# A change to a kernel

A Trainium2 kernel in raw Bass. Each change is traced through the code before it is run; then its result is given, and at the end why.

## The inputs

From the reference program:

~~~python
kernel_name = 'mk_lm_tower_d1_tok_ids2048_r4_6b1248'
_drawn_inputs = setup_inputs
def setup_inputs(seed: int=0):
    np.random.seed(seed)
    _w = jnp.asarray
    def _rec_inputs():
        import jax
        import jax.numpy as jnp
        _rk = jax.random.key(seed)
        x = jax.random.randint(jax.random.fold_in(_rk, 1), (4, 1024), 0, 168, jnp.int32)
        return x
    x = _rec_inputs()
    def _L0_tok_setup():
        import jax, jax.numpy as jnp
        import numpy as np
        NUM_SLOTS = 168
        NUM_CATS = 512
        BATCH, SEQ = (128, 200)
        key = jax.random.key(seed)
        k1, k2 = jax.random.split(key)
        inputs_hour = jax.random.randint(k1, (BATCH, SEQ), 0, NUM_SLOTS)
        catid_time_matrix = jax.random.normal(k2, (NUM_SLOTS, NUM_CATS), dtype=jnp.float32)
        return {'inputs_hour': inputs_hour, 'catid_time_matrix': catid_time_matrix}
    _L0_tok_all = _L0_tok_setup()
    _L0_tok_in = {k: v for k, v in _L0_tok_all.items() if k in ('catid_time_matrix',)}
    del _L0_tok_all
    def _L0_attn_setup():
        import jax, jax.numpy as jnp
        import numpy as np
        import math
        NUM_HEADS = 16
        key = jax.random.key(seed)
        ks = jax.random.split(key, 5)
        B, S, D = (2, 512, 512)
        scale = 1.0 / math.sqrt(D)
        return {'x': jax.random.normal(ks[0], (B, S, D), dtype=jnp.float32), 'Wq': jax.random.normal(ks[1], (D, D), dtype=jnp.float32) * scale, 'Wk': jax.random.normal(ks[2], (D, D), dtype=jnp.float32) * scale, 'Wv': jax.random.normal(ks[3], (D, D), dtype=jnp.float32) * scale, 'Wp': jax.random.normal(ks[4], (D, D), dtype=jnp.float32) * scale}
    _L0_attn_all = _L0_attn_setup()
    _L0_attn_in = {k: v for k, v in _L0_attn_all.items() if k in ('Wq', 'Wk', 'Wv', 'Wp')}
    del _L0_attn_all
    def _L0_ffn_setup():
        import jax, jax.numpy as jnp
        import numpy as np
        B, S, D_IN, D_OUT = (4, 512, 512, 512)
        EPS = 1e-10
        key = jax.random.key(seed)
        kx, kw, kb = jax.random.split(key, 3)
        x = jax.random.normal(kx, (B, S, D_IN), dtype=jnp.float32)
        weight = jax.random.normal(kw, (D_OUT, D_IN), dtype=jnp.float32) * 0.02
        bias = jax.random.normal(kb, (D_OUT,), dtype=jnp.float32) * 0.02
        return {'x': x, 'weight': weight, 'bias': bias}
    _L0_ffn_all = _L0_ffn_setup()
    _L0_ffn_in = {k: v for k, v in _L0_ffn_all.items() if k in ('weight', 'bias')}
    del _L0_ffn_all
    return {'x': x, 'L0_tok_catid_time_matrix': _L0_tok_in['catid_time_matrix'], 'L0_attn_Wq': _L0_attn_in['Wq'], 'L0_attn_Wk': _L0_attn_in['Wk'], 'L0_attn_Wv': _L0_attn_in['Wv'], 'L0_attn_Wp': _L0_attn_in['Wp'], 'L0_ffn_weight': _L0_ffn_in['weight'], 'L0_ffn_bias': _L0_ffn_in['bias']}
def setup_inputs(seed=0):
    import zlib
    import numpy as np
    out = dict(_drawn_inputs(seed))
    spreads = {}
    factors = {}
    for name, (base, spread) in spreads.items():
        noise = np.random.default_rng([zlib.crc32(name.encode()), seed]).standard_normal(out[name].shape)
        drawn = base * np.exp(spread * noise) if base else spread * noise
        out[name] = jnp.asarray(drawn.astype(out[name].dtype))
    for name, factor in factors.items():
        out[name] = (out[name] * factor).astype(out[name].dtype)
    return out
~~~

## The kernel

This version passes the check below. Parts that the changes do not touch are left out, as marked.

~~~python
from contextlib import ExitStack
import concourse.bass as bass
from concourse import mybir
ALU = mybir.AluOpType
ACT = mybir.ActivationFunctionType
AX = mybir.AxisListType
F32 = mybir.dt.float32
F16 = mybir.dt.float16
BF16 = mybir.dt.bfloat16
I32 = mybir.dt.int32
U32 = mybir.dt.uint32
ABSMAX = bass.bass_isa.ReduceOp.absmax
RADD = bass.bass_isa.ReduceOp.add
P = 128
LN_EPS = 1e-5
QUANT_EPS = 1e-10
NEG = -1e30
EXPONENT = 0x7F800000
X_SCALE = 1024.0
def lm_tower_kernel(nc, ids, table, wq_t, wk_t, wv_t, wp_t, wf_t, bias, out, probs_dram):
    B, S = ids.shape
    T, D = table.shape
    H = 16
    HD = D // H
    TB = T - P
    NT = B * S // P
    TPB = S // P
    PAIRS = NT // 2
    KC = D // P
    HG = 3
    NG = -(-H // HG)
    SLOTS = 2 * NG
    UH = 4
    GU = H // UH
# ... lines 35 to 37 left out
    LW, LT, LA = 1, 3, 4
    O_AT = (LA + NG - 1, LA + NG + 1)
    OT_AT = O_AT[1] + 1
    OL_AT = OT_AT + 1
    H_AT = {OL_AT + 1: range(0, 6), OL_AT + 2: range(6, 12)}
    N_AT = OL_AT + 3
    ST_AT = N_AT + 1
    XN_AT = ST_AT + 1
    XT_AT = XN_AT + 1
    XL_AT = XT_AT + 1
    Y_AT = {XL_AT + 1: range(0, 2), XL_AT + 2: range(2, 8)}
    B_AT = XL_AT + 1
    OUT_AT = XL_AT + 3
    BY_DVE = (5,)
    WP_AT, WF_AT = (0, 6), (0, 8)
    MASK_AT = ((1, 0), (1, 2), (2, 0))
    COUNTS_AHEAD = 12
    G_AT = (7, 10, 11, 11)
    PEELED = 3
    INV_SQRT = float(HD) ** -0.5
    ctx = ExitStack()
    with ctx:
        def sb(name, shape, dt):
            return ctx.enter_context(nc.sbuf_tensor(name, shape, dt))
        def sem(name):
            return ctx.enter_context(nc.semaphore(name))
        def pb(name):
            return ctx.enter_context(nc.psum_tensor(name, [P, 512], F32))
        tbl = sb("tbl", [P, 2, D], F32)
        wq = sb("wq", [P, KC, D], F32)
        wk = sb("wk", [P, KC, D], F32)
        wv = sb("wv", [P, KC, D], F32)
        wp = sb("wp", [P, KC, D], F32)
# ... lines 71 to 91 left out
        amax = sb("amax", [P, 4, 2], F32)
# ... lines 93 to 97 left out
        up = sb("up", [P, 4], F32)
# ... lines 99 to 103 left out
        khi = sb("khi", [P, KC, T], F16)
        klo = sb("klo", [P, KC, T], F16)
        kstack = sb("kstack", [P, H, T], F16)
        v_a = sb("v_a", [P, H, V1], F32)
        v_b = sb("v_b", [TB, H, V1], F32)
        v_rest = sb("v_rest", [HG * TB, NG, HG * V1], F32)
        wp_s = wq
        packed = ids_row[:].bitcast(F16).rearrange("p (w c n) -> p w c n", w=4, c=KC)
        wp_hi, wp_lo, wneg, wtern = (packed[:, i] for i in range(4))
        wabs = sb("wabs", [P, 1], F32)
        wsum = sb("wsum", [P, 1], F32)
        thr = sb("thr", [P, 4], F32)
        oh_row = sb("oh_row", [P, 2, B * S], F16)
# ... lines 117 to 121 left out
        NW, NWT = 3, 3
# ... lines 123 to 126 left out
        W = sb("W", [P, NW, HG, T], F32)
        WC = sb("WC", [P, NW, HG * T], F32)
        WT = sb("WT", [P, NWT, 4, P], F32)
# ... lines 130 to 133 left out
        o_hi, o_lo, x_hi, x_lo = (parts[:, i] for i in range(4))
# ... lines 135 to 144 left out
        sc = [pb("sc0"), pb("sc1")]
        ring = [pb("ring0"), pb("ring1")]
        av = [pb("av0"), pb("av1")]
        tl = [pb("tl0"), pb("tl1")]
        s_tbl, s_ids_row, s_ids_col, s_bias = sem("tbl_in"), sem("ids_row_in"), sem("ids_col_in"), sem("bias_in")
        s_wq, s_wk, s_wv, s_wp, s_wf = (sem(f"w{n}_in") for n in "qkvpf")
        s_const, s_zero, s_nmax, s_exp0, s_rsum = (sem(n) for n in ("const_set", "zero_set", "nmax_set", "exp0_done", "rsum_set"))
        s_probs, s_pdram, s_st0, s_var0, s_rstd0, s_lnt = (sem(n) for n in ("probs_set", "probs_stored", "st0_set", "var0_set", "rstd0_set", "lnt_set"))
        s_lntt_ps, s_lntt, s_q_ps, s_k_ps, s_v_ps = (sem(n) for n in ("lntT_psum", "lntT_set", "q_psum", "k_psum", "v_psum"))
        s_amax, s_gmax, s_kmax, s_up, s_downs, s_down = (sem(n) for n in ("amax_set", "gmax_set", "kmax_set", "up_set", "downs_set", "down_set"))
        s_qs, s_qhi, s_qlo = (sem(n) for n in ("qs_set", "qhi_set", "qlo_set"))
        s_ks, s_khi, s_klo, s_kst = (sem(n) for n in ("ks_set", "khi_set", "klo_set", "kstack_in"))
        s_va, s_vb, s_vrest = (sem(n) for n in ("va_set", "vb_set", "vrest_in"))
        s_wps, s_wphi, s_wplo = (sem(n) for n in ("wps_set", "wphi_set", "wplo_set"))
        s_wabs, s_wsum, s_thr, s_wneg, s_wtern = (sem(n) for n in ("wabs_set", "wsum_set", "thr_set", "wneg_set", "wtern_set"))
        s_ohrow, s_ohcol, s_ohsum, s_cnt_ps, s_cnt, s_mask = (sem(n) for n in ("ohrow_set", "ohcol_set", "ohsum_set", "count_psum", "count_set", "mask_set"))
        s_ring_in, s_ring_out = sem("ring_filled"), sem("ring_evacuated")
        s_score, s_nb, s_e = (sem(n) for n in ("scores_ready", "shift_ready", "exp_ready"))
        s_wpool, s_wdve = sem("weighted_by_pool"), sem("weighted_by_dve")
        s_q4 = [sem(f"q4_in{u}") for u in range(GU)]
        s_av, s_now, s_mnow = sem("attended"), sem("count_now_set"), sem("mask_now_set")
        s_rden, s_o, s_ot, s_ohi, s_olo = (sem(n) for n in ("rden_set", "o_ready", "oT_psum", "ohi_ready", "olo_ready"))
        s_h, s_h2, s_st, s_mv, s_vs, s_rstd, s_h2b = (sem(n) for n in ("h_psum", "h2_ready", "stats_ready", "meanvar_ready", "varscaled", "rstd_ready", "h2b_ready"))
        s_xn, s_xt, s_xhi, s_xlo, s_y, s_out = (sem(n) for n in ("xn_ready", "xT_psum", "xhi_ready", "xlo_ready", "y_psum", "out_ready"))
# ... lines 169 to 171 left out
        ids_flat = ids.rearrange("b s -> (b s)")
        def known(p):
            return p.__class__ is int
        def group_behind(p, j, lag):
            back = (j - lag) // SLOTS
            q, jj = p + back, (j - lag) % SLOTS
            if known(p) and not 0 <= q < PAIRS:
                return None
            return q, jj
        def tile_behind(p, j, at):
            if (j - at) % NG:
                return None
            d = (j - at) // NG
            q, s = p + d // 2, d % 2
            if known(p) and not 0 <= q < PAIRS:
                return None
            return q, s
        def gkey(p, j, more=0):
            return p * SLOTS + (j + more)
        def nkey(p, s, more=0):
            return p * 2 + (s + more)
        def wait(eng, s, value):
            if not known(value) or value > 0:
                eng.wait_ge(s, value)
        assert all(G_AT[u] > NG + (UH * u + UH - 1) // HG - 1 for u in range(GU))
        def units_after(j):
            return [u for u in range(GU) if G_AT[u] == j]
        def by_dve(jj):
            return jj % NG in BY_DVE
        DVE_SLOTS = [jj for jj in range(SLOTS) if by_dve(jj)]
        POOL_SLOTS = [jj for jj in range(SLOTS) if not by_dve(jj)]
        def wait_weighted(eng, q, jj):
            if by_dve(jj):
                eng.wait_ge(s_wdve, (q * len(DVE_SLOTS) + (DVE_SLOTS.index(jj) + 1)) * 2)
            else:
                eng.wait_ge(s_wpool, (q * len(POOL_SLOTS) + (POOL_SLOTS.index(jj) + 1)) * 2)
# ... lines 208 to 211 left out
        PER_PAIR = len(uses)
        def ring_index(p, kind, i):
            if known(p) and p < 0:
                return i
            at = uses.index((kind, i))
            if known(p) and p >= PAIRS - 1:
                lost = (GU if p == PAIRS else 0) + sum(k == "g" for k, _ in uses[:at]) * (p == PAIRS - 1)
                return GU - LT + PER_PAIR * p + at - lost
            return p * PER_PAIR + (GU - LT + at)
        def ring_bank(kind, i):
            return (GU - LT + uses.index((kind, i))) % 2
        def ring_of_group(p, j):
            return ring_index(p + (j + LT) // SLOTS, "t", (j + LT) % SLOTS)
        assert PER_PAIR % 2 == 0
        def bank_at(p, kind, i):
            if known(p):
                return ring[ring_index(p, kind, i) % 2]
            return ring[ring_bank(kind, i)]
        def weight(eng, ops, q, jj, c, done):
            n = len(heads[jj % NG])
            eng.wait_ge(s_e, gkey(q, jj, 1))
            if not known(q) or gkey(q, jj) >= NW:
                eng.wait_ge(s_ring_in, ring_of_group(q + (jj - NW) // SLOTS, (jj - NW) % SLOTS) + 1)
            w = W[:, jj % NW, 0:n, :]
            wide = WC[:, jj % NW, 0:n * P].rearrange("p (a t) -> p a t", a=n)
            rest = WC[:, jj % NW, n * P:n * T].rearrange("p (a t) -> p a t", a=n)
            ops.tensor_tensor(wide, w[:, :, 0:P], c[:, :, 0:P].to_broadcast([P, n, P]), ALU.mult).then_inc(done, 1)
            ops.tensor_tensor(rest, w[:, :, P:T], c[:, :, P:T].to_broadcast([P, n, TB]), ALU.mult).then_inc(done, 1)
        block = ctx.enter_context(nc.Block())
        @block.sync
        def _(sp):
            sp.dma_start(tbl[:, 0, :], table[0:P, :]).then_inc(s_tbl, 16)
            sp.dma_start(tbl[0:TB, 1, :], table[P:T, :]).then_inc(s_tbl, 16)
            sp.dma_start(ids_col[:], ids_flat.rearrange("(n p) -> p n", p=P), allow_slow_non_contiguous=True).then_inc(s_ids_col, 16)
            sp.dma_start(wk[:], wk_t.rearrange("(c p) n -> p c n", p=P)).then_inc(s_wk, 16)
            sp.dma_start(ids_row[:], ids_flat.rearrange("(a n) -> a n", a=1).to_broadcast([P, B * S])).then_inc(s_ids_row, 16)
            sp.dma_start(wq[:], wq_t.rearrange("(c p) n -> p c n", p=P)).then_inc(s_wq, 16)
            sp.dma_start(wv[:], wv_t.rearrange("(c p) n -> p c n", p=P)).then_inc(s_wv, 16)
            sp.wait_ge(s_probs, 2)
            sp.dma_start(probs_rows[0:P, :], probs[:, 0, :]).then_inc(s_pdram, 16)
            sp.dma_start(probs_rows[P:T, :], probs[0:TB, 1, :]).then_inc(s_pdram, 16)
            sp.dma_start(wp[:], wp_t.rearrange("(c p) n -> p c n", p=P)).then_inc(s_wp, 16)
            sp.dma_start(wf[:], wf_t.rearrange("(c p) n -> p c n", p=P)).then_inc(s_wf, 16)
            sp.dma_start(bias_b[:], bias.rearrange("(a d) -> a d", a=1).to_broadcast([P, D])).then_inc(s_bias, 16)
            sp.wait_ge(s_khi, 1)
            for r in (0, 1):
                for a in range(4):
                    sp.dma_start(kstack[HD * r:HD * r + HD, a::4, :], khi[HD * a:HD * a + HD, :, :]).then_inc(s_kst, 16)
            sp.wait_ge(s_klo, 1)
            for r in (2, 3):
                for a in range(4):
                    sp.dma_start(kstack[HD * r:HD * r + HD, a::4, :], klo[HD * a:HD * a + HD, :, :]).then_inc(s_kst, 16)
            sp.wait_ge(s_vb, 2)
            sp.wait_ge(s_zero, 2)
            for a in range(HG):
                n = len(range(a, H, HG))
                sp.dma_start(v_rest[TB * a:TB * a + TB, 0:n, V1 * a:V1 * a + V1], v_b[:, a::HG, :]).then_inc(s_vrest, 16)
            def spread(p, u):
                for odd in range(2):
                    for half in range(2):
                        sp.dma_start(q4[64 * half:64 * half + 64, UH * u + odd:UH * u + UH:2, :],
                                     qx[64 * odd:64 * odd + 64, u, :, :]).then_inc(s_q4[u], 16)
            for u in range(GU):
                sp.wait_ge(s_ring_out, u + 1)
                spread(0, u)
            def body(p):
                for j in range(SLOTS):
                    if not known(p) or p < PAIRS - 1:
                        for u in units_after(j):
                            sp.wait_ge(s_ring_out, ring_index(p, "g", u) + 1)
                            spread(p, u)
                    if (t := tile_behind(p, j, OUT_AT)) is not None:
                        q, s = t
                        sp.wait_ge(s_out, nkey(q, s, 1))
                        sp.dma_start(out_rows[bass.ds(q * (2 * P) + s * P, P), :], y[:, s, :]).then_inc(s_store[s], 16)
            for p in range(PEELED):
                body(p)
            with sp.Fori(PEELED, PAIRS - 1) as p:
                body(p)
            body(PAIRS - 1)
            body(PAIRS)
            body(PAIRS + 1)
            for s in range(2):
                sp.wait_ge(s_store[s], 16 * PAIRS)
        @block.gpsimd
        def _(pool):
# ... lines 298 to 302 left out
            nc.gpsimd.memset(ident16[:], 0.0).then_inc(s_const, 1)
            nc.gpsimd.memset(tri[:], 1.0).then_inc(s_const, 1)
            nc.gpsimd.memset(neg_half[:], -0.5).then_inc(s_const, 1)
            pool.wait_ge(s_const, 6)
            nc.gpsimd.affine_select(out=ident[:], in_=ident[:], compare_op=ALU.not_equal, fill=1.0, base=0,
                                    pattern=[[-1, P]], channel_multiplier=1).then_inc(s_const, 1)
            nc.gpsimd.affine_select(out=ident16[:], in_=ident16[:], compare_op=ALU.not_equal, fill=1.0, base=0,
                                    pattern=[[-1, P]], channel_multiplier=1).then_inc(s_const, 1)
            nc.gpsimd.affine_select(out=tri[:], in_=tri[:], compare_op=ALU.is_ge, fill=0.0, base=0,
                                    pattern=[[1, P]], channel_multiplier=-1).then_inc(s_const, 1)
            nc.gpsimd.memset(ones16[:], 1.0).then_inc(s_const, 1)
            nc.gpsimd.memset(amax[:], 0.0).then_inc(s_zero, 1)
            nc.gpsimd.memset(v_rest[:], 0.0).then_inc(s_zero, 1)
            nc.gpsimd.memset(qstack[:, 1], 0.0).then_inc(s_zero, 1)
            pool.wait_ge(s_var0, 2)
            nc.gpsimd.tensor_tensor(rstd0[:, 0:1], var0[:, 0:1], neg_half[:, 0:1], ALU.pow).then_inc(s_rstd0, 1)
            nc.gpsimd.tensor_tensor(rstd0[0:TB, 1:2], var0[0:TB, 1:2], neg_half[0:TB, 0:1], ALU.pow).then_inc(s_rstd0, 1)
            pool.wait_ge(s_ids_col, 16)
            def fetch_ids(q, s):
                nc.gpsimd.tensor_copy(prow_id[:, s:s + 1], ids_col[:, bass.ds(q * 2 + s, 1)]).then_inc(s_pid, 1)
            def fetch(s):
                nc.gpsimd.indirect_dma_start(
                    prow[:, s, :], None, probs_rows[:, :],
                    bass.IndirectOffsetOnAxis(prow_id[:, s:s + 1].bitcast(U32), 0)).then_inc(s_prow[s], 16)
            for s in range(2):
                fetch_ids(0, s)
            pool.wait_ge(s_pdram, 32)
            pool.wait_ge(s_pid, 2)
            for s in range(2):
                fetch(s)
            for i, (w0, w1) in enumerate(((0, 2), (2, 4))):
                pool.wait_ge(s_amax, (4, 7)[i])
                nc.gpsimd.partition_all_reduce(gmax[:, w0:w1, :].rearrange("p a b -> p (a b)"),
                                               amax[:, w0:w1, :].rearrange("p a b -> p (a b)"), P, ABSMAX).then_inc(s_gmax, 1)
            pool.wait_ge(s_wabs, 1)
            nc.gpsimd.partition_all_reduce(wsum[:], wabs[:], P, RADD).then_inc(s_wsum, 1)
            pool.wait_ge(s_cnt, NT)
            pool.wait_ge(s_bias, 16)
            def body(p):
                for j in range(SLOTS):
                    if (t := group_behind(p, j, LW)) is not None and not by_dve(j - LW):
                        q, jj = t
                        if jj % NG == 0:
                            pool.wait_ge(s_now, nkey(q, jj // NG, 1))
                        weight(pool, nc.gpsimd, q, jj, count_now[:, jj // NG:jj // NG + 1, :], s_wpool)
                    if (t := tile_behind(p, j, ST_AT)) is not None:
                        q, s = t
                        pool.wait_ge(s_vs, nkey(q, s, 1))
                        wait(pool, s_xn, nkey(q, s, -1))
                        nc.gpsimd.tensor_tensor(rstd[:, s:s + 1], vs[:, s:s + 1], neg_half[:, 0:1],
                                                ALU.pow).then_inc(s_rstd, 1)
                    if (t := tile_behind(p, j, B_AT)) is not None:
                        q, s = t
                        more = not known(q) or q < PAIRS - 1
                        pool.wait_ge(s_h2, nkey(q, s, 1))
                        if more:
                            fetch_ids(q + 1, s)
                        wait(pool, s_out, nkey(q, s, -1))
                        if more:
                            pool.wait_ge(s_pid, nkey(q, s, 3))
                        nc.gpsimd.tensor_tensor(h2b[:, s, :], h2[:, s, :], bias_b[:], ALU.add).then_inc(s_h2b, 1)
                        if more:
                            fetch(s)
# ... lines 366 to 373 left out
        def _(act):
            for c, n in ((0, P), (1, TB)):
                act.wait_ge(s_nmax, c + 1)
                nc.scalar.activation(probs[0:n, c, :], tbl[0:n, c, :], ACT.Exp, bias=nmax[0:n, c:c + 1],
                                     accum_out=esum[0:n, c:c + 1]).then_inc(s_exp0, 1)
            for half in range(2):
                act.wait_ge(s_lntt_ps, half + 1)
                nc.scalar.copy(lnt_t[:, 2 * half:2 * half + 2, :],
                               tl[half][:, 0:2 * T].rearrange("p (c t) -> p c t", t=T)).then_inc(s_lntt, 1)
            def evacuate_counts(e):
                act.wait_ge(s_cnt_ps, e + 1)
                for b in range(2):
                    nc.scalar.copy(count[:, (2 * (e % 2) + b) * TPB + e // 2, :],
                                   tl[e % 2][:, b * T:b * T + T]).then_inc(s_cnt, 1)
            for e in range(COUNTS_AHEAD):
                evacuate_counts(e)
            act.wait_ge(s_zero, 3)
            for kc, n in ((0, P), (1, TB)):
                act.wait_ge(s_qs, kc + 1)
                src = qs[0:n, kc, :].rearrange("p (h d) -> p h d", h=H)
                nc.scalar.copy(qstack[0:n, kc, :, 0, :], src).then_inc(s_qhi, 1)
            act.wait_ge(s_ks, 2)
            nc.scalar.copy(khi[:], ks[:]).then_inc(s_khi, 1)
            for e in range(COUNTS_AHEAD, 2 * TPB):
                evacuate_counts(e)
            def evacuate_gather(u, bank):
                nc.scalar.copy(qx[:, u, :, :], bank[:].rearrange("p (v i) -> p v i", v=2)).then_inc(s_ring_out, 1)
            for u in range(GU):
                act.wait_ge(s_ring_in, u + 1)
                evacuate_gather(u, ring[u % 2])
            act.wait_ge(s_wf, 16)
            nc.scalar.activation(ids_row[:, 0:KC * D].bitcast(F32), wf[:].rearrange("p c n -> p (c n)"), ACT.Abs,
                                 accum_out=wabs[:]).then_inc(s_wabs, 1)
            def body(p):
                for j in range(SLOTS):
                    if (t := group_behind(p, j, LT)) is not None:
                        q, jj = t
                        act.wait_ge(s_ring_in, ring_index(p, "t", j) + 1)
                        wait(act, s_av, gkey(q, jj, 1 - NWT))
                        used = (HG + 1 if len(heads[jj % NG]) == HG else 2) * P
                        nc.scalar.copy(WT[:, jj % NWT, 0:used // P, :], bank_at(p, "t", j)[:, 0:used].rearrange(
                            "p (a i) -> p a i", i=P)).then_inc(s_ring_out, 1)
                    if not known(p) or p < PAIRS - 1:
                        for u in units_after(j):
                            act.wait_ge(s_ring_in, ring_index(p, "g", u) + 1)
                            act.wait_ge(s_q4[u], p * 64 + 64)
                            evacuate_gather(u, bank_at(p, "g", u))
                    if group_behind(p, j, 0) is not None:
                        n = len(heads[j % NG])
                        act.wait_ge(s_nb, gkey(p, j, 1))
                        if not known(p) or gkey(p, j) >= NW:
                            wait_weighted(act, p + (j - NW) // SLOTS, (j - NW) % SLOTS)
                        for a in range(n):
                            ex = nc.scalar.activation(W[:, j % NW, a, :], sc[j % 2][:, a * T:a * T + T], ACT.Exp,
                                                      bias=nb[:, j % 4, a:a + 1], scale=-1.0)
                        ex.then_inc(s_e, 1)
                    if known(p) and (p, j) == WP_AT:
                        act.wait_ge(s_wps, 1)
                        nc.scalar.copy(wp_hi, wp_s[:]).then_inc(s_wphi, 1)
                    if (t := tile_behind(p, j, OT_AT)) is not None:
                        q, s = t
                        act.wait_ge(s_ot, nkey(q, s, 1))
                        wait(act, s_h, nkey(q, s, -1))
                        nc.scalar.copy(o_hi[:, s], tl[s][:].rearrange("p (c i) -> p c i", c=KC)).then_inc(s_ohi, 1)
                    if (t := tile_behind(p, j, XT_AT)) is not None:
                        q, s = t
                        act.wait_ge(s_xt, nkey(q, s, 1))
                        wait(act, s_y, nkey(q, s, -1))
                        nc.scalar.copy(x_hi[:, s], tl[s][:].rearrange("p (c i) -> p c i", c=KC)).then_inc(s_xhi, 1)
            for p in range(PEELED):
                body(p)
            with act.Fori(PEELED, PAIRS - 1) as p:
                body(p)
            body(PAIRS - 1)
            body(PAIRS)
            body(PAIRS + 1)
        @block.vector
        def _(dve):
            dve.wait_ge(s_tbl, 32)
            for c, n in ((0, P), (1, TB)):
                nc.vector.tensor_reduce(nmax[0:n, c:c + 1], tbl[0:n, c, :], AX.X, ALU.max,
                                        negate=True).then_inc(s_nmax, 1)
            for c, n in ((0, P), (1, TB)):
                dve.wait_ge(s_exp0, c + 1)
                nc.vector.reciprocal(rsum[0:n, c:c + 1], esum[0:n, c:c + 1]).then_inc(s_rsum, 1)
                dve.wait_ge(s_rsum, c + 1)
                nc.vector.tensor_scalar(probs[0:n, c, :], probs[0:n, c, :], rsum[0:n, c:c + 1], None,
                                        ALU.mult).then_inc(s_probs, 1)
            for c, n in ((0, P), (1, TB)):
                dve.wait_ge(s_probs, c + 1)
# ... lines 464 to 470 left out
            def one_hot(b):
                nc.vector.tensor_tensor(
                    oh_col[:, b], ids_col[:, b * TPB:(b + 1) * TPB].unsqueeze(2).to_broadcast([P, TPB, T]),
                    id_free[:].unsqueeze(1).to_broadcast([P, TPB, T]), ALU.is_equal).then_inc(s_ohcol, 1)
            one_hot(0)
            for c, n in ((0, P), (1, TB)):
                dve.wait_ge(s_rstd0, c + 1)
                nc.vector.tensor_scalar(lnt[0:n, c, :], probs[0:n, c, :], mv0[0:n, c, 0:1], rstd0[0:n, c:c + 1],
                                        ALU.subtract, ALU.mult).then_inc(s_lnt, 1)
            for b in range(1, B):
                one_hot(b)
# ... lines 482 to 488 left out
            for c in range(2):
                nc.vector.tensor_scalar(oh_row[:, c, :], ids_row[:], id_part[:, c:c + 1], None,
                                        ALU.is_equal).then_inc(s_ohrow, 1)
            dve.wait_ge(s_zero, 1)
            for c in range(2):
                dve.wait_ge(s_k_ps, c + 1)
                nc.vector.tensor_reduce(amax[:, 1, c:c + 1], av[c][:, 0:2 * T], AX.X, ALU.max,
                                        apply_absolute_value=True).then_inc(s_amax, 1)
            for c, n in ((0, P), (1, TB)):
                dve.wait_ge(s_q_ps, c + 1)
                nc.vector.tensor_reduce(amax[0:n, 0, c:c + 1], sc[c][0:n, :], AX.X, ALU.max,
                                        apply_absolute_value=True).then_inc(s_amax, 1)
            def scale_up(i, w0, w1):
                dve.wait_ge(s_gmax, i + 1)
                nc.vector.tensor_reduce(kmax[:, w0:w1], gmax[:, w0:w1, :], AX.X, ALU.max).then_inc(s_kmax, 1)
                dve.wait_ge(s_kmax, 4 * i + 1)
                nc.vector.tensor_scalar(kmag[:, w0:w1], kmax[:, w0:w1], 1e-18, None, ALU.max).then_inc(s_kmax, 1)
                dve.wait_ge(s_kmax, 4 * i + 2)
                nc.vector.tensor_scalar(power[:, w0:w1].bitcast(U32), kmag[:, w0:w1].bitcast(U32), EXPONENT, None,
                                        ALU.bitwise_and).then_inc(s_kmax, 1)
                nc.vector.tensor_scalar(upinv[:, w0:w1].bitcast(U32), kmag[:, w0:w1].bitcast(U32), EXPONENT, EXPONENT,
                                        ALU.bitwise_and, ALU.bitwise_xor).then_inc(s_kmax, 1)
                dve.wait_ge(s_kmax, 4 * i + 4)
                nc.vector.tensor_scalar(up[:, w0:w1], upinv[:, w0:w1], 4096.0, None, ALU.mult).then_inc(s_up, 1)
            scale_up(0, 0, 2)
            nc.vector.tensor_tensor(downs[:, 0:1], power[:, 0:1], power[:, 1:2], ALU.mult).then_inc(s_downs, 1)
            dve.wait_ge(s_downs, 1)
            nc.vector.tensor_scalar(down[:, 0:1], downs[:, 0:1], -2.0 ** -26, INV_SQRT, ALU.mult, ALU.mult).then_inc(s_down, 1)
            dve.wait_ge(s_up, 1)
            for kc, n in ((0, P), (1, TB)):
                nc.vector.tensor_scalar(qs[0:n, kc, :], sc[kc][0:n, :], up[0:n, 0:1], None, ALU.mult).then_inc(s_qs, 1)
            for c in range(2):
                nc.vector.tensor_scalar(ks[:, 2 * c:2 * c + 2, :].rearrange("p c t -> p (c t)"), av[c][:, 0:2 * T],
                                        up[:, 1:2], None, ALU.mult).then_inc(s_ks, 1)
            for kc, n in ((0, P), (1, TB)):
                dve.wait_ge(s_qs, kc + 1)
                dve.wait_ge(s_qhi, kc + 1)
                nc.vector.tensor_tensor(qstack[0:n, kc, :, 1, :], qs[0:n, kc, :].rearrange("p (h d) -> p h d", h=H),
                                        qstack[0:n, kc, :, 0, :], ALU.subtract).then_inc(s_qlo, 1)
            dve.wait_ge(s_khi, 1)
            dve.wait_ge(s_ks, 2)
            nc.vector.tensor_tensor(klo[:], ks[:], khi[:], ALU.subtract).then_inc(s_klo, 1)
            dve.wait_ge(s_wp, 16)
            nc.vector.tensor_reduce(amax[:, 3, 0:1], wp[:].rearrange("p c n -> p (c n)"), AX.X, ALU.max,
                                    apply_absolute_value=True).then_inc(s_amax, 1)
            for c, n in ((0, P), (1, TB)):
                dve.wait_ge(s_v_ps, c + 1)
                nc.vector.tensor_reduce(amax[0:n, 2, c:c + 1], ring[c][0:n, :], AX.X, ALU.max,
                                        apply_absolute_value=True).then_inc(s_amax, 1)
            scale_up(1, 2, 4)
            dve.wait_ge(s_up, 2)
            nc.vector.tensor_scalar(v_b[:, :, 0:HD], ring[1][0:TB, :].rearrange("p (h d) -> p h d", h=H), up[0:TB, 2:3],
                                    None, ALU.mult).then_inc(s_vb, 1)
            nc.vector.memset(v_b[:, :, HD:V1], 1.0).then_inc(s_vb, 1)
            nc.vector.tensor_scalar(v_a[:, :, 0:HD], ring[0][:].rearrange("p (h d) -> p h d", h=H), up[:, 2:3],
                                    None, ALU.mult).then_inc(s_va, 1)
            nc.vector.memset(v_a[:, :, HD:V1], 1.0).then_inc(s_va, 1)
            dve.wait_ge(s_cnt, NT)
            def make_mask(b):
                h = slice(b * TPB, (b + 1) * TPB)
                nc.vector.tensor_scalar(mask[:, h, :], count[:, h, :], 0.0, NEG, ALU.is_equal, ALU.mult).then_inc(s_mask, 1)
            make_mask(0)
            def prepare_wp():
                nc.vector.tensor_tensor(downs[:, 1:2], power[:, 2:3], power[:, 3:4], ALU.mult).then_inc(s_downs, 1)
                dve.wait_ge(s_downs, 2)
                nc.vector.tensor_scalar(down[:, 1:2], downs[:, 1:2], 2.0 ** -26, None, ALU.mult).then_inc(s_down, 1)
                nc.vector.tensor_scalar(wp_s[:], wp[:], up[:, 3:4], None, ALU.mult).then_inc(s_wps, 1)
                dve.wait_ge(s_wphi, 1)
                dve.wait_ge(s_wps, 1)
                nc.vector.tensor_tensor(wp_lo, wp_s[:], wp_hi, ALU.subtract).then_inc(s_wplo, 1)
            def prepare_wf():
                dve.wait_ge(s_wsum, 1)
                nc.vector.tensor_scalar(thr[:, 0:1], wsum[:], 1.0 / (D * D), None, ALU.mult).then_inc(s_thr, 1)
                dve.wait_ge(s_thr, 1)
                nc.vector.tensor_scalar(thr[:, 1:2], thr[:, 0:1], QUANT_EPS, 0.5, ALU.add, ALU.mult).then_inc(s_thr, 1)
                nc.vector.tensor_scalar(thr[:, 3:4], thr[:, 0:1], 1.0 / X_SCALE, None, ALU.mult).then_inc(s_thr, 1)
                dve.wait_ge(s_thr, 3)
                nc.vector.tensor_scalar(thr[:, 2:3], thr[:, 1:2], -1.0, None, ALU.mult).then_inc(s_thr, 1)
                dve.wait_ge(s_thr, 4)
                nc.vector.tensor_scalar(wneg, wf[:], thr[:, 2:3], None, ALU.is_lt).then_inc(s_wneg, 1)
                dve.wait_ge(s_wneg, 1)
                nc.vector.scalar_tensor_tensor(out=wtern.rearrange("p c n -> p (c n)"),
                                               in0=wf[:].rearrange("p c n -> p (c n)"), scalar=thr[:, 1:2],
                                               in1=wneg.rearrange("p c n -> p (c n)"), op0=ALU.is_gt,
                                               op1=ALU.subtract).then_inc(s_wtern, 1)
            dve.wait_ge(s_down, 1)
            scores_out = dve.alloc_register("scores_out")
            def copy_mask(q, s):
                nc.vector.tensor_copy(mask_now[:, s % 2:s % 2 + 1, :],
                                      mask[:, bass.ds(q * 2 + s, 1), :]).then_inc(s_mnow, 1)
# ... lines 579 to 682 left out
        def _(pe):
# ... lines 684 to 693 left out
            def counts(n):
                for _ in range(n):
# ... lines 696 to 701 left out
                    if e == 0:
                        pe.wait_ge(s_lntt, 2)
                    wait(pe, s_cnt, 2 * (e - 1))
                    bank = tl[e % 2][:, 0:2 * T].rearrange("p (b t) -> p b t", b=2)
                    mm = nc.tensor.matmul(bank, tri[:], oh_col[:, 2 * b2:2 * b2 + 2, c, :], start=True, stop=(c == 0))
# ... lines 707 to 714 left out
                    mm = nc.tensor.matmul(av[g // 2][:, (g % 2) * T:(g % 2) * T + T], wk[:, c, g * P:g * P + P],
                                          lnt_t[:, c, :], start=(c == 0), stop=(c == KC - 1), skip_group_check=True)
                if g % 2:
                    mm.then_inc(s_k_ps, 1)
            for w, loaded, banks, made in ((wq, s_wq, sc, s_q_ps), (wv, s_wv, ring, s_v_ps)):
                pe.wait_ge(loaded, 16)
                for kc, (t0, n) in enumerate(((0, P), (P, TB))):
                    for c in range(KC):
                        mm = nc.tensor.matmul(banks[kc][0:n, :], lnt_t[:, c, t0:t0 + n], w[:, c, :],
                                              start=(c == 0), stop=(c == KC - 1))
                        if c == KC - 1:
                            mm.then_inc(made, 1)
                        counts(1)
            def gather(pair, u, bank):
                for v in range(UH // 2):
                    for kc in range(2):
                        rhs = oh_row[:, kc, bass.ds(pair * (2 * P), 2 * P)]
                        mm = nc.tensor.matmul(bank[:, v * 2 * P:(v + 1) * 2 * P],
                                              qstack[:, kc, UH * u + 2 * v:UH * u + 2 * v + 2, :, :].rearrange(
                                                  "p h r d -> p (h r d)"), rhs, start=(kc == 0), stop=(kc == 1))
                mm.then_inc(s_ring_in, 1)
            pe.wait_ge(s_ohrow, 2)
            pe.wait_ge(s_qlo, 2)
            pe.wait_ge(s_qhi, 2)
            pe.wait_ge(s_zero, 3)
            pe.wait_ge(s_va, 2)
            for u in range(GU):
                wait(pe, s_ring_out, u - 1)
                gather(0, u, ring[u % 2])
            pe.wait_ge(s_ks, 2)
            pe.wait_ge(s_kst, 16 * 16)
            pe.wait_ge(s_vrest, 16 * HG)
            def scores(p, j):
                s, g = j // NG, j % NG
                n = len(heads[g])
                for u in sorted({heads[g][0] // UH, heads[g][-1] // UH}):
                    pe.wait_ge(s_q4[u], p * 64 + 64)
                wait(pe, s_e, gkey(p, j, -1))
                for a, h in enumerate(heads[g]):
                    mm = nc.tensor.matmul(sc[j % 2][:, a * T:a * T + T], q4[:, h, s * P:s * P + P], kstack[:, h, :],
                                          start=True, stop=True, skip_group_check=True)
                mm.then_inc(s_score, 1)
            def transposes(p, j):
                q, jj = group_behind(p, j, LT)
                n = len(heads[jj % NG])
                e = ring_index(p, "t", j)
                pe.wait_ge(s_ring_out, e - 1)
                wait_weighted(pe, q, jj)
                bank, w = bank_at(p, "t", j), WC[:, jj % NW, :]
                for a in range(n):
                    nc.tensor.transpose(bank[:, a * P:a * P + P], w[:, a * P:a * P + P], ident[:])
                nc.tensor.transpose(bank[0:n * TB, n * P:n * P + P], w[:, n * P:n * T], ident[:]).then_inc(s_ring_in, 1)
            def attend(q, jj):
                s, g = jj // NG, jj % NG
                n = len(heads[g])
                pe.wait_ge(s_ring_out, ring_of_group(q, jj) + 1)
                b = 0 if heads[g][0] < HB0 else 1
                if heads[g][0] in (0, HB0):
                    wait(pe, s_o, nkey(q, s) * 2 + (b - 1))
                first = heads[g][0] in (0, HB0)
                for a, h in enumerate(heads[g]):
                    at = V1 * (h - HB0 * b)
                    nc.tensor.matmul(av[b][:, at:at + V1], WT[:, jj % NWT, a, :], v_a[:, h, :],
                                     start=(first and a == 0), stop=False, skip_group_check=True)
                at = V1 * (heads[g][0] - HB0 * b)
                nc.tensor.matmul(av[b][:, at:at + n * V1], WT[0:n * TB, jj % NWT, n, :], v_rest[0:n * TB, g, 0:n * V1],
                                 start=False, stop=(g in (NG // 2 - 1, NG - 1)), skip_group_check=True).then_inc(s_av, 1)
            def turn(src, s):
                for c in range(KC):
                    mm = nc.tensor.transpose(tl[s][:, c * P:c * P + P], src[:, s, c * P:c * P + P], ident[:])
                return mm
            wp_passes = [(c, a, b) for c in range(KC) for a, b in ((o_hi, wp_hi), (o_hi, wp_lo), (o_lo, wp_hi))]
            wf_passes = [(c, a, wtern) for a in (x_hi, x_lo) for c in range(KC)]
            def project(s, passes, which):
                for i in which:
                    c, a, b = passes[i]
                    mm = nc.tensor.matmul(tl[s][:], a[:, s, c, :], b[:, c, :], start=(i == 0), stop=(i == len(passes) - 1))
                return mm
            def body(p):
                for j in range(SLOTS):
                    if group_behind(p, j, 0) is not None:
                        scores(p, j)
                    if group_behind(p, j, LT) is not None:
                        transposes(p, j)
                    if (t := group_behind(p, j, LA)) is not None:
                        attend(*t)
                    if not known(p) or p < PAIRS - 1:
                        for u in units_after(j):
                            pe.wait_ge(s_ring_out, ring_index(p, "g", u) - 1)
                            gather(p + 1, u, bank_at(p, "g", u))
                    if (t := tile_behind(p, j, OT_AT)) is not None:
                        q, s = t
                        pe.wait_ge(s_o, nkey(q, s) * 2 + 2)
                        wait(pe, s_out, nkey(q, s, -1))
                        turn(o32, s).then_inc(s_ot, 1)
                    for at, which in H_AT.items():
                        if (t := tile_behind(p, j, at)) is not None:
                            q, s = t
                            if which[0] == 0:
                                pe.wait_ge(s_olo, nkey(q, s, 1))
                                if known(q) and q == 0:
                                    pe.wait_ge(s_wplo, 1)
                            mm = project(s, wp_passes, which)
                            if which[-1] == len(wp_passes) - 1:
                                mm.then_inc(s_h, 1)
                    if (t := tile_behind(p, j, XT_AT)) is not None:
                        q, s = t
                        pe.wait_ge(s_xn, nkey(q, s, 1))
                        turn(xn, s).then_inc(s_xt, 1)
                    for at, which in Y_AT.items():
                        if (t := tile_behind(p, j, at)) is not None:
                            q, s = t
                            if which[0] == 0:
                                pe.wait_ge(s_xlo, nkey(q, s, 1))
                                if known(q) and q == 0:
                                    pe.wait_ge(s_wtern, 1)
                            mm = project(s, wf_passes, which)
                            if which[-1] == len(wf_passes) - 1:
                                mm.then_inc(s_y, 1)
# ... lines 834 to 840 left out
def kernel(x, L0_tok_catid_time_matrix, L0_attn_Wq, L0_attn_Wk, L0_attn_Wv, L0_attn_Wp, L0_ffn_weight, L0_ffn_bias):
# ... lines 842 to 855 left out
    args = [nc.dram_tensor(n, a.shape, mybir.dt.from_np(a.dtype), kind="ExternalInput").ap() for n, a in arrays.items()]
    shape = (*arrays["ids"].shape, arrays["table"].shape[1])
    out = nc.dram_tensor("out", shape, F32, kind="ExternalOutput").ap()
    scratch = nc.dram_tensor("probs_by_id", arrays["table"].shape, F32, kind="Internal").ap()
# ... lines 860 to 863 left out
~~~

## The check

Each version is built for the chip and then run in the instruction-level simulator with its race detector on. The run must end, and the outputs must be finite and agree with the reference within bounds. A version can fail by a data race, a semaphore race, a deadlock, NaN or inf, wrong values, a read of memory that it has not written, or a refusal by the build. The simulator fills memory that was never written with NaN and refuses most reads of bytes that still belong to an earlier tile.

## Change 1, to the kernel above

~~~diff
--- before.py
+++ after.py
@@ -51,6 +51,7 @@
     BY_DVE = (5,)
     WP_AT, WF_AT = (0, 6), (0, 8)
     MASK_AT = ((1, 0), (1, 2), (2, 0))
+    KLO_BY_POOL = [(2, 2), (2, 3), (3, 0), (3, 1), (3, 2), (3, 3)]
     COUNTS_AHEAD = 12
     G_AT = (7, 10, 11, 11)
     PEELED = 3
@@ -107,7 +108,6 @@
         v_a = sb("v_a", [P, H, V1], F32)
         v_b = sb("v_b", [TB, H, V1], F32)
         v_rest = sb("v_rest", [HG * TB, NG, HG * V1], F32)
-        wp_s = wq
         packed = ids_row[:].bitcast(F16).rearrange("p (w c n) -> p w c n", w=4, c=KC)
         wp_hi, wp_lo, wneg, wtern = (packed[:, i] for i in range(4))
         wabs = sb("wabs", [P, 1], F32)
@@ -153,9 +153,9 @@
         s_lntt_ps, s_lntt, s_q_ps, s_k_ps, s_v_ps = (sem(n) for n in ("lntT_psum", "lntT_set", "q_psum", "k_psum", "v_psum"))
         s_amax, s_gmax, s_kmax, s_up, s_downs, s_down = (sem(n) for n in ("amax_set", "gmax_set", "kmax_set", "up_set", "downs_set", "down_set"))
         s_qs, s_qhi, s_qlo = (sem(n) for n in ("qs_set", "qhi_set", "qlo_set"))
-        s_ks, s_khi, s_klo, s_kst = (sem(n) for n in ("ks_set", "khi_set", "klo_set", "kstack_in"))
+        s_ks, s_khi, s_klo, s_kst, s_kst_pool = (sem(n) for n in ("ks_set", "khi_set", "klo_set", "kstack_in", "kstack_in_by_pool"))
         s_va, s_vb, s_vrest = (sem(n) for n in ("va_set", "vb_set", "vrest_in"))
-        s_wps, s_wphi, s_wplo = (sem(n) for n in ("wps_set", "wphi_set", "wplo_set"))
+        s_wphi, s_wplo = (sem(n) for n in ("wphi_set", "wplo_set"))
         s_wabs, s_wsum, s_thr, s_wneg, s_wtern = (sem(n) for n in ("wabs_set", "wsum_set", "thr_set", "wneg_set", "wtern_set"))
         s_ohrow, s_ohcol, s_ohsum, s_cnt_ps, s_cnt, s_mask = (sem(n) for n in ("ohrow_set", "ohcol_set", "ohsum_set", "count_psum", "count_set", "mask_set"))
         s_ring_in, s_ring_out = sem("ring_filled"), sem("ring_evacuated")
@@ -260,7 +260,8 @@
             sp.wait_ge(s_klo, 1)
             for r in (2, 3):
                 for a in range(4):
-                    sp.dma_start(kstack[HD * r:HD * r + HD, a::4, :], klo[HD * a:HD * a + HD, :, :]).then_inc(s_kst, 16)
+                    if (r, a) not in KLO_BY_POOL:
+                        sp.dma_start(kstack[HD * r:HD * r + HD, a::4, :], klo[HD * a:HD * a + HD, :, :]).then_inc(s_kst, 16)
             sp.wait_ge(s_vb, 2)
             sp.wait_ge(s_zero, 2)
             for a in range(HG):
@@ -330,10 +331,17 @@
             pool.wait_ge(s_pid, 2)
             for s in range(2):
                 fetch(s)
-            for i, (w0, w1) in enumerate(((0, 2), (2, 4))):
-                pool.wait_ge(s_amax, (4, 7)[i])
+            def reduce_amax(w0, w1):
                 nc.gpsimd.partition_all_reduce(gmax[:, w0:w1, :].rearrange("p a b -> p (a b)"),
                                                amax[:, w0:w1, :].rearrange("p a b -> p (a b)"), P, ABSMAX).then_inc(s_gmax, 1)
+            pool.wait_ge(s_amax, 5)
+            reduce_amax(0, 2)
+            pool.wait_ge(s_klo, 1)
+            for i, (r, a) in enumerate(KLO_BY_POOL):
+                if i == len(KLO_BY_POOL) // 2:
+                    pool.wait_ge(s_amax, 7)
+                    reduce_amax(2, 4)
+                nc.gpsimd.dma_start(kstack[HD * r:HD * r + HD, a::4, :], klo[HD * a:HD * a + HD, :, :]).then_inc(s_kst_pool, 16)
             pool.wait_ge(s_wabs, 1)
             nc.gpsimd.partition_all_reduce(wsum[:], wabs[:], P, RADD).then_inc(s_wsum, 1)
             pool.wait_ge(s_cnt, NT)
@@ -400,10 +408,14 @@
                 nc.scalar.copy(qx[:, u, :, :], bank[:].rearrange("p (v i) -> p v i", v=2)).then_inc(s_ring_out, 1)
             for u in range(GU):
                 act.wait_ge(s_ring_in, u + 1)
-                evacuate_gather(u, ring[u % 2])
+                evacuate_gather(u, sc[u % 2])
             act.wait_ge(s_wf, 16)
+            act.wait_ge(s_ohrow, 2)
             nc.scalar.activation(ids_row[:, 0:KC * D].bitcast(F32), wf[:].rearrange("p c n -> p (c n)"), ACT.Abs,
                                  accum_out=wabs[:]).then_inc(s_wabs, 1)
+            act.wait_ge(s_up, 2)
+            act.wait_ge(s_wabs, 1)
+            nc.scalar.activation(wp_hi, wp[:], ACT.Copy, scale=up[:, 3:4]).then_inc(s_wphi, 1)
             def body(p):
                 for j in range(SLOTS):
                     if (t := group_behind(p, j, LT)) is not None:
@@ -427,19 +439,6 @@
                             ex = nc.scalar.activation(W[:, j % NW, a, :], sc[j % 2][:, a * T:a * T + T], ACT.Exp,
                                                       bias=nb[:, j % 4, a:a + 1], scale=-1.0)
                         ex.then_inc(s_e, 1)
-                    if known(p) and (p, j) == WP_AT:
-                        act.wait_ge(s_wps, 1)
-                        nc.scalar.copy(wp_hi, wp_s[:]).then_inc(s_wphi, 1)
-                    if (t := tile_behind(p, j, OT_AT)) is not None:
-                        q, s = t
-                        act.wait_ge(s_ot, nkey(q, s, 1))
-                        wait(act, s_h, nkey(q, s, -1))
-                        nc.scalar.copy(o_hi[:, s], tl[s][:].rearrange("p (c i) -> p c i", c=KC)).then_inc(s_ohi, 1)
-                    if (t := tile_behind(p, j, XT_AT)) is not None:
-                        q, s = t
-                        act.wait_ge(s_xt, nkey(q, s, 1))
-                        wait(act, s_y, nkey(q, s, -1))
-                        nc.scalar.copy(x_hi[:, s], tl[s][:].rearrange("p (c i) -> p c i", c=KC)).then_inc(s_xhi, 1)
             for p in range(PEELED):
                 body(p)
             with act.Fori(PEELED, PAIRS - 1) as p:
@@ -494,6 +493,9 @@
                 dve.wait_ge(s_k_ps, c + 1)
                 nc.vector.tensor_reduce(amax[:, 1, c:c + 1], av[c][:, 0:2 * T], AX.X, ALU.max,
                                         apply_absolute_value=True).then_inc(s_amax, 1)
+            dve.wait_ge(s_wp, 16)
+            nc.vector.tensor_reduce(amax[:, 3, 0:1], wp[:].rearrange("p c n -> p (c n)"), AX.X, ALU.max,
+                                    apply_absolute_value=True).then_inc(s_amax, 1)
             for c, n in ((0, P), (1, TB)):
                 dve.wait_ge(s_q_ps, c + 1)
                 nc.vector.tensor_reduce(amax[0:n, 0, c:c + 1], sc[c][0:n, :], AX.X, ALU.max,
@@ -528,9 +530,6 @@
             dve.wait_ge(s_khi, 1)
             dve.wait_ge(s_ks, 2)
             nc.vector.tensor_tensor(klo[:], ks[:], khi[:], ALU.subtract).then_inc(s_klo, 1)
-            dve.wait_ge(s_wp, 16)
-            nc.vector.tensor_reduce(amax[:, 3, 0:1], wp[:].rearrange("p c n -> p (c n)"), AX.X, ALU.max,
-                                    apply_absolute_value=True).then_inc(s_amax, 1)
             for c, n in ((0, P), (1, TB)):
                 dve.wait_ge(s_v_ps, c + 1)
                 nc.vector.tensor_reduce(amax[0:n, 2, c:c + 1], ring[c][0:n, :], AX.X, ALU.max,
@@ -552,10 +551,11 @@
                 nc.vector.tensor_tensor(downs[:, 1:2], power[:, 2:3], power[:, 3:4], ALU.mult).then_inc(s_downs, 1)
                 dve.wait_ge(s_downs, 2)
                 nc.vector.tensor_scalar(down[:, 1:2], downs[:, 1:2], 2.0 ** -26, None, ALU.mult).then_inc(s_down, 1)
-                nc.vector.tensor_scalar(wp_s[:], wp[:], up[:, 3:4], None, ALU.mult).then_inc(s_wps, 1)
                 dve.wait_ge(s_wphi, 1)
-                dve.wait_ge(s_wps, 1)
-                nc.vector.tensor_tensor(wp_lo, wp_s[:], wp_hi, ALU.subtract).then_inc(s_wplo, 1)
+                nc.vector.scalar_tensor_tensor(out=wp_lo.rearrange("p c n -> p (c n)"),
+                                               in0=wp[:].rearrange("p c n -> p (c n)"), scalar=up[:, 3:4],
+                                               in1=wp_hi.rearrange("p c n -> p (c n)"), op0=ALU.mult,
+                                               op1=ALU.subtract).then_inc(s_wplo, 1)
             def prepare_wf():
                 dve.wait_ge(s_wsum, 1)
                 nc.vector.tensor_scalar(thr[:, 0:1], wsum[:], 1.0 / (D * D), None, ALU.mult).then_inc(s_thr, 1)
@@ -737,13 +737,13 @@
             pe.wait_ge(s_qlo, 2)
             pe.wait_ge(s_qhi, 2)
             pe.wait_ge(s_zero, 3)
-            pe.wait_ge(s_va, 2)
             for u in range(GU):
                 wait(pe, s_ring_out, u - 1)
-                gather(0, u, ring[u % 2])
+                gather(0, u, sc[u % 2])
+            pe.wait_ge(s_ring_out, GU)
             pe.wait_ge(s_ks, 2)
-            pe.wait_ge(s_kst, 16 * 16)
-            pe.wait_ge(s_vrest, 16 * HG)
+            pe.wait_ge(s_kst, 16 * (16 - len(KLO_BY_POOL)))
+            pe.wait_ge(s_kst_pool, 16 * len(KLO_BY_POOL))
             def scores(p, j):
                 s, g = j // NG, j % NG
                 n = len(heads[g])
@@ -759,6 +759,8 @@
                 n = len(heads[jj % NG])
                 e = ring_index(p, "t", j)
                 pe.wait_ge(s_ring_out, e - 1)
+                if known(p) and gkey(q, jj) == 0:
+                    pe.wait_ge(s_va, 2)
                 wait_weighted(pe, q, jj)
                 bank, w = bank_at(p, "t", j), WC[:, jj % NW, :]
                 for a in range(n):
@@ -769,6 +771,9 @@
                 n = len(heads[g])
                 pe.wait_ge(s_ring_out, ring_of_group(q, jj) + 1)
                 b = 0 if heads[g][0] < HB0 else 1
+                if known(q) and gkey(q, jj) == 0:
+                    pe.wait_ge(s_va, 2)
+                    pe.wait_ge(s_vrest, 16 * HG)
                 if heads[g][0] in (0, HB0):
                     wait(pe, s_o, nkey(q, s) * 2 + (b - 1))
                 first = heads[g][0] in (0, HB0)
~~~

### Trace

**Step 1. The hunks in order.**
- Adds the list `KLO_BY_POOL`, six (r, a) pairs.
- Drops `wp_s = wq`.
- Adds the semaphore `s_kst_pool` and drops `s_wps`.
- SP skips six of the eight `klo` DMAs.
- Pool: first reduction waits for `s_amax` 5, then `s_klo`, six DMAs into `kstack`, second reduction between them.
- ACT prologue: gathers are evacuated from `sc`, a wait on `s_ohrow` is added, and `wp_hi` is written from `wp` scaled by `up[:, 3:4]`.
- ACT body: the `WP_AT` block goes, and so do the `OT_AT` block (`o_hi`, `s_ohi`) and the `XT_AT` block (`x_hi`, `s_xhi`).
- DVE: the `wp` reduction into `amax[:, 3, 0:1]` moves ahead of the q reductions.
- DVE: `wp_lo` becomes one `scalar_tensor_tensor`.
- PE: gathers go into `sc`, the `kst` waits are split, and the `s_va` and `s_vrest` waits move into `transposes` and `attend`.

**Step 2. The kstack DMAs.** Does every row block get written once and counted? SP issues 8 for r = 0, 1, then (2,0) and (2,1): 10, which is 160. PE waits `16 * (16 - 6)` = 160. Pool issues 6, which is 96, and PE waits 96. Pool has waited `s_klo` 1 before the first. The partitions are 64 to 127 for r = 2, 3, with source and destination 32 partitions each. `klo` and `kstack` are both F16, so no cast occurs. Only full totals are waited for, so sharing a semaphore between DMAs does no harm. Closed by the two PE waits.

**Step 3. The amax counts.** Could Pool reduce before the right columns are ready? DVE order is now k (2), wp (3), q (5), v (7). Pool's 5 covers k and q, and 7 covers v and wp. Zeroing precedes all of these through `dve.wait_ge(s_zero, 1)`, with the `amax` memset as the first increment of that semaphore. The wp DMA on SP depends only on `s_probs` 2, which DVE has produced earlier, so `dve.wait_ge(s_wp, 16)` can be met. `gmax` 2 needs amax 7, and nothing on DVE before the v reductions needs `gmax` 2. No cycle arises here.

**Step 4. Gathers in sc.** Does `gather(0, 0, sc[0])` overwrite q while DVE reads it? DVE's `qs` writes read `sc[0]` and `sc[1]`; the `qlo` writes follow `dve.wait_ge(s_qs, kc + 1)`, and PE waits `s_qlo` 2. For u = 2, PE waits `s_ring_out` 1, so `sc[0]` is evacuated; for u = 3 it waits 2, covering `sc[1]`. Before scores, `pe.wait_ge(s_ring_out, GU)` is 4, so both banks are drained. Closed.

**Step 5. The ring banks that still hold v.** Formerly the gather wait on `s_va` protected them. The first writer of `ring` is now `transposes(0, 3)`, with q = 0, jj = 0, so `gkey` is 0 and `s_va` 2 is waited for. `v_a` and `v_b` are read from `ring` by DVE before that second increment, `v_b` first and the `v_a` memset last. Body gathers come at j = 7 or later, after that wait in PE order. In `attend(0, 0)`, `s_vrest` 48 is waited for before the first `v_rest` read. Closed.

**Step 6. The ids_row alias.** `ids_row` holds 4096 four-byte words; the abs scratch fills 2048 words, exactly `wp_hi` and `wp_lo`. It now waits `s_ohrow` 2, so DVE's one-hot reads are complete. `wp_hi` is written after `act.wait_ge(s_wabs, 1)`. DVE writes `wp_lo` after `s_wphi` 1, which follows the scratch write. `up[:, 3:4]` is ready at `s_up` 2. A per-partition scale is an operand the Trainium skill's ScalarE page allows. `wp_lo` = wp·up − wp_hi, the same quantity as before. In `prepare_wp` the `s_wps` wait goes with its increment and with its ACT reader. PE's wait on `s_wplo` still has its producer. Closed.

**Step 7. ACT's wait on `s_up` 2.** Might it close a cycle? DVE needs `s_gmax` 2, Pool needs `s_klo` and amax 7, and DVE needs `s_khi`, which ACT raises earlier. PE's v matmuls interleave `counts(1)`, whose evacuations precede ACT's gathers. No link leads back to ACT's new wait.

**Step 8. The removed ACT blocks.** Which lines now fill `o_hi` and `x_hi`? The removed lines were
`nc.scalar.copy(o_hi[:, s], tl[s]...).then_inc(s_ohi, 1)` and `nc.scalar.copy(x_hi[:, s], tl[s]...).then_inc(s_xhi, 1)`.
No added line of the diff names `o_hi`, `x_hi`, `s_ohi` or `s_xhi` as a target. The ACT body now contains only WT evacuation, gather evacuation and the exponentials. Yet `wp_passes` still uses `(o_hi, wp_hi), (o_hi, wp_lo)`, and `wf_passes` uses `x_hi`.

With NG = 6: `O_AT` = (9, 11), `OT_AT` = 12, `OL_AT` = 13, first `H_AT` = 14. At p = 1, j = 0, `tile_behind(1, 0, 12)` gives d = -2, so (q, s) = (0, 0). PE waits `s_o` 2, runs `turn(o32, 0)` and raises `s_ot` to 1. ACT no longer answers. At p = 1, j = 2, PE executes `pe.wait_ge(s_olo, 1)` before reading `o_hi`.

**Step 9. Who raises s_olo.** The DVE lines that write `o_lo` are left out and the change does not touch them. PE's own waits before its first `o_hi` read are on `s_olo` and `s_wplo`, with none on `s_ohi`. In the passing kernel, `o_lo`, the remainder after `o_hi`, needs `o_hi` as an input. So its producer waits on `s_ohi` at nkey(0, 0, 1) = 1. The printed increment of `s_ohi` was the removed one, and the semaphore now stays at 0.

**Step 10. How the stall spreads.** DVE, in order, stops at that wait. PE stops at `s_olo` 1. DVE also supplies the score shifts `s_nb`, so ACT stops at `s_nb`, and behind ACT Pool stops at `s_e` and SP at `s_ring_out`. No engine gets past pair 1. Without the hidden wait, the producer of `o_lo` would read `o_hi` that no copy had filled; step 9 makes the wait the first thing met.

**Step 11. Weighing.** The prologue moves in steps 2 to 7 all close. The loss of both evacuation copies is certain on every schedule, and it strands DVE on `s_ohi` and PE on `s_olo` before any unwritten `o_hi` byte is read. The forecast is a hang in the second trip of the body, with a read of unwritten data as the lesser alternative.

Verdict before the run: it deadlocks (chance of passing: 3 in 100).

### Result

The version read memory that it had not written, or went out of bounds.

~~~text
RuntimeError: Attempt to read data for psum tensor ring1 (id: 4) accessed memory that's partially uninitialized
~~~

## Trying a fix

The message names a read of partly unwritten `ring1`. With n = 3, `transposes` writes columns 384 to 511 through `bank[0:n * TB, ...]`, 120 partitions, while ACT copies `used` = 512 columns on all 128. The prologue gathers formerly filled both ring banks. `gather(0, u, sc[u % 2])` moved them, so `ring[1]` holds only the 40 partitions of v's second part; `ring[0]` got all 128. Partitions 120 to 127 of that block are unwritten at its first evacuation. ACT must copy the last block from the written partitions only; `attend` reads no others. Narrowing the copy keeps the gathers in `sc`. Separately, steps 8 to 10 found the missing `o_hi` and `x_hi` copies, a later fault; both blocks are restored.

~~~diff
--- before.py
+++ after.py
@@ -423,7 +423,9 @@
                         act.wait_ge(s_ring_in, ring_index(p, "t", j) + 1)
                         wait(act, s_av, gkey(q, jj, 1 - NWT))
-                        used = (HG + 1 if len(heads[jj % NG]) == HG else 2) * P
-                        nc.scalar.copy(WT[:, jj % NWT, 0:used // P, :], bank_at(p, "t", j)[:, 0:used].rearrange(
-                            "p (a i) -> p a i", i=P)).then_inc(s_ring_out, 1)
+                        n = len(heads[jj % NG])
+                        bank = bank_at(p, "t", j)
+                        nc.scalar.copy(WT[:, jj % NWT, 0:n, :], bank[:, 0:n * P].rearrange("p (a i) -> p a i", i=P))
+                        nc.scalar.copy(WT[0:n * TB, jj % NWT, n, :],
+                                       bank[0:n * TB, n * P:n * P + P]).then_inc(s_ring_out, 1)
                     if not known(p) or p < PAIRS - 1:
                         for u in units_after(j):
@@ -440,4 +442,14 @@
                                                       bias=nb[:, j % 4, a:a + 1], scale=-1.0)
                         ex.then_inc(s_e, 1)
+                    if (t := tile_behind(p, j, OT_AT)) is not None:
+                        q, s = t
+                        act.wait_ge(s_ot, nkey(q, s, 1))
+                        wait(act, s_h, nkey(q, s, -1))
+                        nc.scalar.copy(o_hi[:, s], tl[s][:].rearrange("p (c i) -> p c i", c=KC)).then_inc(s_ohi, 1)
+                    if (t := tile_behind(p, j, XT_AT)) is not None:
+                        q, s = t
+                        act.wait_ge(s_xt, nkey(q, s, 1))
+                        wait(act, s_y, nkey(q, s, -1))
+                        nc.scalar.copy(x_hi[:, s], tl[s][:].rearrange("p (c i) -> p c i", c=KC)).then_inc(s_xhi, 1)
             for p in range(PEELED):
                 body(p)
~~~

Each evacuation now reads exactly what `transposes` wrote and fills what `attend` reads. One increment of `s_ring_out` per group remains, on the second copy, as `s_e` already sits on the last of several exponentials, so ring counts hold. The restored blocks raise `s_ohi` and `s_xhi` as before. The risk is a fault in left-out lines or an ordering conflict in the moved prologue that the early stop hid; steps 2 to 7 make that unlikely. Chance of passing: 88 in 100.

The patched version passed the check.

The run confirms the narrowed copies and restored blocks together, neither alone nor on a chip. The patch cures the fault: the unwritten bytes are no longer read. It adds one ACT copy per group and takes back the removal of the `OT_AT` and `XT_AT` blocks. "ACT must copy" is too strong: a gather of u = 1 kept in `ring[1]`, behind `s_va` 2, would fill it too. That the second fault is a hang rests on left-out lines.

## Why change 1 failed

The rule comes from the check's statement: a copy such as ACT's may touch only bytes written before it, whether or not anything uses the result. Before the change the whole-bank prologue gathers met it for the wide `WT` copies. On a chip this read returns old bytes that nothing consumes, so only the checker objects. The second fault has its own rule: a wait for at least a count ends only if some line still raises that semaphore.

The trace in hindsight. Step 5 went wrong. It took "The ring banks that still hold v" only as an overwrite question and closed on `s_va`. It assumed that the old gathers gave `ring` nothing but ordering. Comparing `[:, 0:used]` with `bank[0:n * TB, ...]`, and then `banks[kc][0:n, :]` with n = TB for `ring[1]`, would have shown the gap. Step 4 followed the gathers into `sc` and did not ask what the bank they left had lost.

Steps 8 to 10 found a real second fault, the removed `o_hi`/`x_hi` copies; the patched version restores them. It comes later: PE's `s_olo` wait stands at p = 1, j = 2, while the `ring` copies start in pair 0. The first run stopped before that point, so no run shows the predicted hang. Step 11 was wrong that the moves of steps 2 to 7 "all close", and so in its forecast that the run would hang first: among unwritten reads it weighed only `o_hi` bytes.

To carry over. When a change moves or removes writes to a buffer, compare each later read of that buffer, partition by column, with the writes that remain; the writes that went may have been its only full initialisation.
